# Placement of the MLP stages for the last super-tiles, loop trip counts on three engines, and extra TensorE work in the final step

A Trainium2 kernel in raw Bass, reviewed for correctness before it was run.

## The reference

~~~python
import numpy as np
import jax
import jax.numpy as jnp
def _softmax(x, axis=-1):
    return jax.nn.softmax(x, axis=axis)
def _gelu(x):
    return jax.nn.gelu(x, approximate=True)
def _silu(x):
    return jax.nn.silu(x)
def _sigmoid(x):
    return jax.nn.sigmoid(x)
def _layernorm(x, axis=-1, eps=1e-05):
    m = jnp.mean(x, axis=axis, keepdims=True)
    v = jnp.var(x, axis=axis, keepdims=True)
    return (x - m) / jnp.sqrt(v + eps)
def _scatter_add(tgt, idx, src, axis=0):
    return tgt.at[idx].add(src)
def _segment_sum(src, seg, n):
    return jax.ops.segment_sum(src, seg, n)
kernel_name = 'mk_dlrm_tower_d1_rec_r8_b14fba'
def setup_inputs(seed: int=0):
    np.random.seed(seed)
    _w = jnp.asarray
    def _rec_inputs():
        import jax
        import jax.numpy as jnp
        _tk = jax.random.key(seed)
        dense_ctx = jax.random.normal(jax.random.fold_in(_tk, 190), (2048, 16), jnp.float32)
        ids = jnp.stack([jax.random.randint(jax.random.fold_in(_tk, 200 + f), (2048,), 0, v, jnp.int32) for f, v in enumerate([12500, 12500, 12500, 1250, 12500, 12500, 12500, 125000, 12500, 1250, 1000, 1000, 1250, 1000, 1250, 1250, 1250, 12500, 1000, 12500, 12500, 125000, 1000, 1250, 1000, 1250, 1000, 1000, 12500, 12500, 1000, 12500])], axis=1)
        tbl_0 = 0.05 * jax.random.normal(jax.random.fold_in(_tk, 500 + 0), (12500, 64), jnp.float32)
        tbl_1 = 0.05 * jax.random.normal(jax.random.fold_in(_tk, 500 + 1), (12500, 64), jnp.float32)
        tbl_2 = 0.05 * jax.random.normal(jax.random.fold_in(_tk, 500 + 2), (12500, 64), jnp.float32)
        tbl_3 = 0.05 * jax.random.normal(jax.random.fold_in(_tk, 500 + 3), (1250, 64), jnp.float32)
        tbl_4 = 0.05 * jax.random.normal(jax.random.fold_in(_tk, 500 + 4), (12500, 64), jnp.float32)
        tbl_5 = 0.05 * jax.random.normal(jax.random.fold_in(_tk, 500 + 5), (12500, 64), jnp.float32)
        tbl_6 = 0.05 * jax.random.normal(jax.random.fold_in(_tk, 500 + 6), (12500, 64), jnp.float32)
        tbl_7 = 0.05 * jax.random.normal(jax.random.fold_in(_tk, 500 + 7), (125000, 64), jnp.float32)
        tbl_8 = 0.05 * jax.random.normal(jax.random.fold_in(_tk, 500 + 8), (12500, 64), jnp.float32)
        tbl_9 = 0.05 * jax.random.normal(jax.random.fold_in(_tk, 500 + 9), (1250, 64), jnp.float32)
        tbl_10 = 0.05 * jax.random.normal(jax.random.fold_in(_tk, 500 + 10), (1000, 64), jnp.float32)
        tbl_11 = 0.05 * jax.random.normal(jax.random.fold_in(_tk, 500 + 11), (1000, 64), jnp.float32)
        tbl_12 = 0.05 * jax.random.normal(jax.random.fold_in(_tk, 500 + 12), (1250, 64), jnp.float32)
        tbl_13 = 0.05 * jax.random.normal(jax.random.fold_in(_tk, 500 + 13), (1000, 64), jnp.float32)
        tbl_14 = 0.05 * jax.random.normal(jax.random.fold_in(_tk, 500 + 14), (1250, 64), jnp.float32)
        tbl_15 = 0.05 * jax.random.normal(jax.random.fold_in(_tk, 500 + 15), (1250, 64), jnp.float32)
        tbl_16 = 0.05 * jax.random.normal(jax.random.fold_in(_tk, 500 + 16), (1250, 64), jnp.float32)
        tbl_17 = 0.05 * jax.random.normal(jax.random.fold_in(_tk, 500 + 17), (12500, 64), jnp.float32)
        tbl_18 = 0.05 * jax.random.normal(jax.random.fold_in(_tk, 500 + 18), (1000, 64), jnp.float32)
        tbl_19 = 0.05 * jax.random.normal(jax.random.fold_in(_tk, 500 + 19), (12500, 64), jnp.float32)
        tbl_20 = 0.05 * jax.random.normal(jax.random.fold_in(_tk, 500 + 20), (12500, 64), jnp.float32)
        tbl_21 = 0.05 * jax.random.normal(jax.random.fold_in(_tk, 500 + 21), (125000, 64), jnp.float32)
        tbl_22 = 0.05 * jax.random.normal(jax.random.fold_in(_tk, 500 + 22), (1000, 64), jnp.float32)
        tbl_23 = 0.05 * jax.random.normal(jax.random.fold_in(_tk, 500 + 23), (1250, 64), jnp.float32)
        tbl_24 = 0.05 * jax.random.normal(jax.random.fold_in(_tk, 500 + 24), (1000, 64), jnp.float32)
        tbl_25 = 0.05 * jax.random.normal(jax.random.fold_in(_tk, 500 + 25), (1250, 64), jnp.float32)
        tbl_26 = 0.05 * jax.random.normal(jax.random.fold_in(_tk, 500 + 26), (1000, 64), jnp.float32)
        tbl_27 = 0.05 * jax.random.normal(jax.random.fold_in(_tk, 500 + 27), (1000, 64), jnp.float32)
        tbl_28 = 0.05 * jax.random.normal(jax.random.fold_in(_tk, 500 + 28), (12500, 64), jnp.float32)
        tbl_29 = 0.05 * jax.random.normal(jax.random.fold_in(_tk, 500 + 29), (12500, 64), jnp.float32)
        tbl_30 = 0.05 * jax.random.normal(jax.random.fold_in(_tk, 500 + 30), (1000, 64), jnp.float32)
        tbl_31 = 0.05 * jax.random.normal(jax.random.fold_in(_tk, 500 + 31), (12500, 64), jnp.float32)
        _rk = jax.random.fold_in(_tk, 7)
        W_top1 = 0.0441942 * jax.random.normal(jax.random.fold_in(_tk, 801), (512, 512), jnp.float32)
        W_top2 = 0.0441942 * jax.random.normal(jax.random.fold_in(_tk, 802), (512, 256), jnp.float32)
        W_top3 = 0.0625 * jax.random.normal(jax.random.fold_in(_tk, 803), (256, 1), jnp.float32)
        b_top1 = jnp.zeros((512,), jnp.float32)
        b_top2 = jnp.zeros((256,), jnp.float32)
        return (dense_ctx, ids, tbl_0, tbl_1, tbl_2, tbl_3, tbl_4, tbl_5, tbl_6, tbl_7, tbl_8, tbl_9, tbl_10, tbl_11, tbl_12, tbl_13, tbl_14, tbl_15, tbl_16, tbl_17, tbl_18, tbl_19, tbl_20, tbl_21, tbl_22, tbl_23, tbl_24, tbl_25, tbl_26, tbl_27, tbl_28, tbl_29, tbl_30, tbl_31, W_top1, b_top1, W_top2, b_top2, W_top3)
    dense_ctx, ids, tbl_0, tbl_1, tbl_2, tbl_3, tbl_4, tbl_5, tbl_6, tbl_7, tbl_8, tbl_9, tbl_10, tbl_11, tbl_12, tbl_13, tbl_14, tbl_15, tbl_16, tbl_17, tbl_18, tbl_19, tbl_20, tbl_21, tbl_22, tbl_23, tbl_24, tbl_25, tbl_26, tbl_27, tbl_28, tbl_29, tbl_30, tbl_31, W_top1, b_top1, W_top2, b_top2, W_top3 = _rec_inputs()
    def _L0_rec_setup():
        import jax, jax.numpy as jnp
        import numpy as np
        NUM_FIELDS = 32
        key = jax.random.key(seed)
        x = jax.random.normal(key, (2048, NUM_FIELDS, 64), dtype=jnp.float32)
        return {'x': x}
    _L0_rec_all = _L0_rec_setup()
    _L0_rec_in = {k: v for k, v in _L0_rec_all.items() if k in ()}
    del _L0_rec_all
    return {'dense_ctx': dense_ctx, 'ids': ids, 'tbl_0': tbl_0, 'tbl_1': tbl_1, 'tbl_2': tbl_2, 'tbl_3': tbl_3, 'tbl_4': tbl_4, 'tbl_5': tbl_5, 'tbl_6': tbl_6, 'tbl_7': tbl_7, 'tbl_8': tbl_8, 'tbl_9': tbl_9, 'tbl_10': tbl_10, 'tbl_11': tbl_11, 'tbl_12': tbl_12, 'tbl_13': tbl_13, 'tbl_14': tbl_14, 'tbl_15': tbl_15, 'tbl_16': tbl_16, 'tbl_17': tbl_17, 'tbl_18': tbl_18, 'tbl_19': tbl_19, 'tbl_20': tbl_20, 'tbl_21': tbl_21, 'tbl_22': tbl_22, 'tbl_23': tbl_23, 'tbl_24': tbl_24, 'tbl_25': tbl_25, 'tbl_26': tbl_26, 'tbl_27': tbl_27, 'tbl_28': tbl_28, 'tbl_29': tbl_29, 'tbl_30': tbl_30, 'tbl_31': tbl_31, 'W_top1': W_top1, 'b_top1': b_top1, 'W_top2': W_top2, 'b_top2': b_top2, 'W_top3': W_top3}
def reference(dense_ctx, ids, tbl_0, tbl_1, tbl_2, tbl_3, tbl_4, tbl_5, tbl_6, tbl_7, tbl_8, tbl_9, tbl_10, tbl_11, tbl_12, tbl_13, tbl_14, tbl_15, tbl_16, tbl_17, tbl_18, tbl_19, tbl_20, tbl_21, tbl_22, tbl_23, tbl_24, tbl_25, tbl_26, tbl_27, tbl_28, tbl_29, tbl_30, tbl_31, W_top1, b_top1, W_top2, b_top2, W_top3):
    import jax
    import jax.numpy as jnp
    def _L0_rec_ref(x):
        import jax, jax.numpy as jnp
        import numpy as np
        NUM_FIELDS = 32
        n = x.shape[1]
        gram = jnp.einsum('bnd,bmd->bnm', x, x)
        rows, cols = jnp.triu_indices(n, k=1)
        inner_product = gram[:, rows, cols][..., None]
        return inner_product
    e = jnp.stack([tbl_0[ids[:, 0]], tbl_1[ids[:, 1]], tbl_2[ids[:, 2]], tbl_3[ids[:, 3]], tbl_4[ids[:, 4]], tbl_5[ids[:, 5]], tbl_6[ids[:, 6]], tbl_7[ids[:, 7]], tbl_8[ids[:, 8]], tbl_9[ids[:, 9]], tbl_10[ids[:, 10]], tbl_11[ids[:, 11]], tbl_12[ids[:, 12]], tbl_13[ids[:, 13]], tbl_14[ids[:, 14]], tbl_15[ids[:, 15]], tbl_16[ids[:, 16]], tbl_17[ids[:, 17]], tbl_18[ids[:, 18]], tbl_19[ids[:, 19]], tbl_20[ids[:, 20]], tbl_21[ids[:, 21]], tbl_22[ids[:, 22]], tbl_23[ids[:, 23]], tbl_24[ids[:, 24]], tbl_25[ids[:, 25]], tbl_26[ids[:, 26]], tbl_27[ids[:, 27]], tbl_28[ids[:, 28]], tbl_29[ids[:, 29]], tbl_30[ids[:, 30]], tbl_31[ids[:, 31]]], axis=1)
    z = _L0_rec_ref(e)
    z = z.reshape(z.shape[0], -1)
    h = jnp.concatenate([z, dense_ctx], axis=1)
    h = jnp.maximum(h @ W_top1 + b_top1, 0.0)
    h = jnp.maximum(h @ W_top2 + b_top2, 0.0)
    y = h @ W_top3
    return y
_drawn_inputs = setup_inputs
def setup_inputs(seed=0):
    import zlib
    import numpy as np
    out = dict(_drawn_inputs(seed))
    spreads = {'b_top1': (0.0, 0.1), 'b_top2': (0.0, 0.1)}
    factors = {}
    for name, (base, spread) in spreads.items():
        noise = np.random.default_rng([zlib.crc32(name.encode()), seed]).standard_normal(out[name].shape)
        drawn = base * np.exp(spread * noise) if base else spread * noise
        out[name] = jnp.asarray(drawn.astype(out[name].dtype))
    for name, factor in factors.items():
        out[name] = (out[name] * factor).astype(out[name].dtype)
    return out
~~~

## The kernel before

This version passed the check below.

~~~python
from contextlib import ExitStack
import numpy as np
import concourse.bass as bass
from concourse import mybir
BATCH, FIELDS, DIM, DENSE = 2048, 32, 64, 16
HIDDEN1, HIDDEN2 = 512, 256
P = 128
TILES = 2
SUPER = TILES * P
SUPERS = BATCH // SUPER
HALF = FIELDS // 2
QUAD = P // FIELDS
QUADS = SUPER // QUAD
BATCH_Q = 8
GRAM_BATCHES = QUADS // BATCH_Q
GROUP_F = 4
GROUPS = FIELDS // GROUP_F
CHUNKS = HALF // QUAD
OT1, OT2 = HIDDEN1 // P, HIDDEN2 // P
VOCAB = [12500, 12500, 12500, 1250, 12500, 12500, 12500, 125000, 12500, 1250, 1000, 1000, 1250, 1000, 1250, 1250,
         1250, 12500, 1000, 12500, 12500, 125000, 1000, 1250, 1000, 1250, 1000, 1000, 12500, 12500, 1000, 12500]
LOOKED_UP = sorted(range(FIELDS), key=lambda f: (VOCAB[f], f))[:11]
GATHERED = [f for f in range(FIELDS) if f not in LOOKED_UP]
SLOT_FIELD = LOOKED_UP + GATHERED
UNITS = len(LOOKED_UP)
GATHERS_IN = [sum(slot >= UNITS for slot in range(g * GROUP_F, (g + 1) * GROUP_F)) for g in range(GROUPS)]
TP = 125
SPAN = [VOCAB[f] // TP for f in LOOKED_UP]
SPAN_MAX = max(SPAN)
assert max(VOCAB[f] for f in LOOKED_UP) < 2048
SPAN_AT = [sum(SPAN[:u]) for u in range(UNITS + 1)]
PARTS = 3
RING = 4
PIECES = [(0, 3), (3, 6), (6, 9), (9, UNITS)]
PIECE_OF = [p for p, (a, b) in enumerate(PIECES) for _ in range(a, b)]
TURN_UNITS = [[]] * 2 + [[u] for u in range(GROUPS - 2)]
GRAM_UNITS = [[u] for u in range(GROUPS - 2, UNITS)]
GRAM_UNITS += [[]] * (GRAM_BATCHES - len(GRAM_UNITS))
READY_MADE = 3
assert READY_MADE < RING and READY_MADE <= PIECES[0][1] and not any(GRAM_UNITS[GRAM_BATCHES - READY_MADE + 1:])
CONVERT_BEFORE = range(GRAM_BATCHES - len(PIECES), GRAM_BATCHES)
assert not any(GRAM_UNITS[CONVERT_BEFORE[0] + 2:])
SP_MOVES = 3
LAYER1_BEFORE, LAYER2_BEFORE, LAYER3_BEFORE = (4, 5), 6, 7
EMPTY = 2 * GROUPS
GRAM_EMPTY = 2
Y_EMPTY = 2
def slot_meaning():
    pair = {}
    for a in range(FIELDS):
        for b in range(a + 1, FIELDS):
            pair[a, b] = len(pair)
    rows = np.zeros((P, CHUNKS), np.int64)
    second = np.zeros((FIELDS, HALF), np.int32)
    for n in range(FIELDS):
        for j in range(HALF):
            second[n, j] = j <= n if n < HALF else n - HALF < j
            other = HALF + j if second[n, j] else j
            if n == HALF + j:
                row = len(pair) + j
            else:
                row = pair[tuple(sorted((SLOT_FIELD[n], SLOT_FIELD[other])))]
            rows[(j // CHUNKS) * FIELDS + n, j % CHUNKS] = row
    assert sorted(rows.ravel()) == list(range(HIDDEN1))
    return rows, np.tile(second, (QUAD, QUAD))
def build(nc, ids, tables, dense, w1, b1, w2, b2, w3, identity, second, looked_ids, first_rows, out):
    fp32, i32, bf16, fp16 = mybir.dt.float32, mybir.dt.int32, mybir.dt.bfloat16, mybir.dt.float16
    ALU, ACT, AX = mybir.AluOpType, mybir.ActivationFunctionType, mybir.AxisListType
    ids_v = ids.rearrange("(s t p) f -> s p t f", t=TILES, p=P)
    ctx = ExitStack()
    with ctx:
        def sb(name, shape, dt):
            return ctx.enter_context(nc.sbuf_tensor(name, shape, dt))
        def ps(name, shape, dt):
            return ctx.enter_context(nc.psum_tensor(name, shape, dt))
        def sem(name):
            return ctx.enter_context(nc.semaphore(name))
        index = sb("index", [P, 2, TILES, FIELDS], i32)
        rows = sb("rows", [P, 2, FIELDS, TILES, DIM], fp32)
        emb_t = sb("emb_t", [P, P, FIELDS], fp32)
        folded = sb("folded", [P, 2, QUAD, HALF, QUADS], fp32)
        pairs = sb("pairs", [P, 2, QUAD, CHUNKS, QUADS], fp32)
        h1 = sb("h1", [P, OT1, SUPER], fp32)
        h2 = sb("h2", [P, OT2, SUPER], fp32)
        y = sb("y", [1, BATCH], fp32)
        w1_sb = sb("w1_sb", [P, CHUNKS, HIDDEN1], fp32)
        w2_sb = sb("w2_sb", [P, OT1, HIDDEN2], fp32)
        w3_sb = sb("w3_sb", [P, OT2], fp32)
        b1_sb = sb("b1_sb", [P, OT1], fp32)
        b2_sb = sb("b2_sb", [P, OT2], fp32)
        ident_sb = sb("ident_sb", [P, P], fp32)
        second_sb = sb("second_sb", [P, QUAD * HALF], i32)
        split_sb = sb("split_sb", [TP, SPAN_AT[-1], PARTS, DIM], bf16)
        first_sb = sb("first_sb", [TP, len(PIECES)], fp32)
        ids32 = sb("ids32", [TP, UNITS, SUPER], i32)
        place = sb("place", [TP, UNITS, SUPER], fp16)
        onehot = sb("onehot", [TP, RING, SPAN_MAX, SUPER], bf16)
        spare = [emb_t[0:TP].rearrange("p b f -> p (b f)"), folded[0:TP, 1].rearrange("p i j q -> p (i j q)")]
        per_spare = (UNITS + 1) // 2
        whole = [spare[u // per_spare][:, (SPAN_AT[u] - SPAN_AT[u - u % per_spare]) * DIM:
                                       (SPAN_AT[u + 1] - SPAN_AT[u - u % per_spare]) * DIM] for u in range(UNITS)]
        residue = [h1[0:TP].rearrange("p o b -> p (o b)"), pairs[0:TP, 0].rearrange("p i j q -> p (i j q)")]
        turn_ps = ps("turn_ps", [P, 2, GROUP_F, P], fp32)
        gram_ps = ps("gram_ps", [P, 2, TILES, BATCH_Q // TILES, 2, QUAD * HALF], fp32)
        mlp_ps = ps("mlp_ps", [P, 2, 2, SUPER], fp32)
        turn_bank = [mlp_ps[:, h].rearrange("p a b -> p (a b)").rearrange("p (k b) -> p k b", k=GROUP_F)
                     for h in range(2)] + [turn_ps[:, 0], turn_ps[:, 1]]
        index_loaded = [sem("index_loaded_even"), sem("index_loaded_odd")]
        rows_landed = [[sem(f"rows_landed_{p}_{g}") for g in range(GROUPS)] for p in range(2)]
        weights_loaded = sem("weights_loaded")
        ident_loaded = sem("ident_loaded")
        second_loaded = sem("second_loaded")
        turned = sem("turned")
        turned_drained = sem("turned_drained")
        turned_by_dve = sem("turned_by_dve")
        gram_ready = sem("gram_ready")
        first_copied = sem("first_copied")
        second_copied = sem("second_copied")
        pairs_moved = sem("pairs_moved")
        moved_by_pool = sem("moved_by_pool")
        dense_placed = [sem("dense_placed_even"), sem("dense_placed_odd")]
        layer1_ready = sem("layer1_ready")
        h1_ready = sem("h1_ready")
        layer2_ready = sem("layer2_ready")
        h2_ready = sem("h2_ready")
        layer3_ready = sem("layer3_ready")
        y_ready = sem("y_ready")
        y_stored = sem("y_stored")
        whole_loaded = [sem(f"whole_loaded_{u}") for u in range(UNITS)]
        first_loaded = sem("first_loaded")
        ids32_loaded = sem("ids32_loaded")
        ids_converted = sem("ids_converted")
        high_split = sem("high_split")
        high_taken = sem("high_taken")
        middle_split = sem("middle_split")
        table_split = sem("table_split")
        onehot_ready = sem("onehot_ready")
        lookup_ready = sem("lookup_ready")
        looked_up = sem("looked_up")
        gathers_begun = sem("gathers_begun")
        folds_begun = sem("folds_begun")
        block = ctx.enter_context(nc.Block())
        ids_v = ids.rearrange("(s t p) f -> s p t f", t=TILES, p=P)
        WEIGHTS = 5
        def move_cells(engine, i, jq, parity):
            return engine.dma_start(pairs[FIELDS * jq:FIELDS * (jq + 1), parity, i],
                                    folded[FIELDS * i:FIELDS * (i + 1), parity, i, CHUNKS * jq:CHUNKS * (jq + 1), :])
        @block.sync
        def _(sp):
            sp.dma_start(index[:, 0], ids_v[0]).then_inc(index_loaded[0], 16)
            sp.dma_start(index[:, 1], ids_v[1]).then_inc(index_loaded[1], 16)
            sp.dma_start(first_sb[:], first_rows).then_inc(first_loaded, 16)
            for u, f in enumerate(LOOKED_UP):
                sp.dma_start(whole[u], tables[f].rearrange("(p c) d -> p (c d)", p=TP)).then_inc(whole_loaded[u], 16)
                if u == 1:
                    sp.dma_start(ids32[:], looked_ids[0:1].to_broadcast([TP, UNITS, SUPER])).then_inc(ids32_loaded, 16)
            sp.dma_start(ident_sb[:], identity).then_inc(ident_loaded, 16)
            sp.dma_start(second_sb[:], second).then_inc(second_loaded, 16)
            for to, of in ((w1_sb, w1), (b1_sb, b1), (w2_sb, w2), (b2_sb, b2), (w3_sb, w3)):
                sp.dma_start(to[:], of).then_inc(weights_loaded, 16)
            def rearrange_pairs(s, parity, own=QUAD):
                sp.wait_ge(second_copied, GRAM_EMPTY + GRAM_BATCHES * (s + 1))
                for i in range(own):
                    for jq in range(QUAD):
                        move_cells(sp, i, jq, parity).then_inc(pairs_moved, 16)
                sp.wait_ge(pairs_moved, 16 * QUAD * QUAD * s + 16 * QUAD * own)
                if own < QUAD:
                    sp.wait_ge(moved_by_pool, 16 * QUAD * (QUAD - own))
                for jj in range(CHUNKS):
                    sp.dma_start(pairs[HALF + jj:P:FIELDS + CHUNKS, parity, :, jj, :],
                                 dense[s].rearrange("(a b) (i q) -> b a i q", b=CHUNKS, i=QUAD)[jj]
                                 ).then_inc(dense_placed[parity], 16)
            def refill_index(s, parity):
                sp.wait_ge(turned, GROUPS * (s - 1))
                sp.dma_start(index[:, parity], ids_v[s]).then_inc(index_loaded[parity], 16)
            def refill_ids32(s):
                sp.wait_ge(ids_converted, len(PIECES) * s)
                sp.dma_start(ids32[:], looked_ids[bass.ds(s, 1)].to_broadcast([TP, UNITS, SUPER])
                             ).then_inc(ids32_loaded, 16)
            refill_ids32(1)
            with sp.Fori(0, SUPERS // 2 - 1) as pair:
                refill_index(2 * pair + 2, 0)
                refill_ids32(2 * pair + 2)
                rearrange_pairs(2 * pair, 0)
                refill_index(2 * pair + 3, 1)
                refill_ids32(2 * pair + 3)
                rearrange_pairs(2 * pair + 1, 1)
            refill_ids32(SUPERS)
            rearrange_pairs(SUPERS - 2, 0)
            rearrange_pairs(SUPERS - 1, 1, own=SP_MOVES)
            sp.wait_ge(y_ready, Y_EMPTY + SUPERS)
            sp.dma_start(out.rearrange("b o -> o b"), y[:]).then_inc(y_stored, 16)
            sp.wait_ge(y_stored, 16)
        @block.gpsimd
        def _(pool):
            def gather(s, parity, turn):
                pool.wait_ge(index_loaded[parity], 16 * (turn + 1))
                pool.wait_ge(turned_drained, EMPTY + GROUPS * (s - 1))
                pool.sem_inc(gathers_begun, 1)
                for slot in range(UNITS, FIELDS):
                    f = SLOT_FIELD[slot]
                    for t in range(TILES):
                        nc.gpsimd.indirect_dma_start(
                            rows[:, parity, slot, t, :], None, tables[f][:, :],
                            bass.IndirectOffsetOnAxis(index[:, parity, t, f:f + 1], 0),
                        ).then_inc(rows_landed[parity][slot // GROUP_F], 16)
            with pool.Fori(0, SUPERS // 2) as pair:
                gather(2 * pair, 0, pair)
                gather(2 * pair + 1, 1, pair)
            pool.wait_ge(second_copied, GRAM_EMPTY + GRAM_BATCHES * SUPERS)
            for i in range(SP_MOVES, QUAD):
                for jq in range(QUAD):
                    move_cells(pool, i, jq, 1).then_inc(moved_by_pool, 16)
        @block.tensor
        def _(pe):
            def transpose_group(s, parity, turn, g, banks):
                if g == 0:
                    pe.wait_ge(looked_up, UNITS * (s + 1))
                if GATHERS_IN[g]:
                    pe.wait_ge(rows_landed[parity][g], 16 * TILES * GATHERS_IN[g] * (turn + 1))
                if g == 1:
                    pe.wait_ge(y_ready, Y_EMPTY + s - (1 if banks == 2 else 2))
                if g >= banks and banks == 2:
                    pe.wait_ge(turned_drained, EMPTY + GROUPS * s + g - 1)
                elif g >= banks:
                    if g % 2:
                        pe.wait_ge(turned_by_dve, (g - 1) // 2 - 1)
                    else:
                        pe.wait_ge(turned_drained, EMPTY + GROUPS * s + g // 2 - 1)
                for k in range(GROUP_F):
                    last = nc.tensor.transpose(turn_bank[g % banks][:, k, :],
                                               rows[:, parity, GROUP_F * g + k].rearrange("p t d -> p (t d)"), ident_sb[:])
                last.then_inc(turned, 1)
            def look_up(s, u, first=False):
                n = UNITS * s + u
                if first:
                    pe.wait_ge(table_split, u + 1)
                if u >= 2:
                    pe.wait_ge(looked_up, n - 1)
                pe.wait_ge(onehot_ready, n + 1)
                for t in range(TILES):
                    for c in range(SPAN[u]):
                        last = nc.tensor.matmul(
                            turn_ps[:, u % 2].rearrange("p k b -> p (k b)")[:, t * PARTS * DIM:(t + 1) * PARTS * DIM],
                            onehot[:, u % RING, c, P * t:P * (t + 1)],
                            split_sb[:, SPAN_AT[u] + c].rearrange("p a d -> p (a d)"),
                            start=(c == 0), stop=(c == SPAN[u] - 1))
                last.then_inc(lookup_ready, 1)
            def gram_batch(s, k):
                pe.wait_ge(second_copied, GRAM_EMPTY + GRAM_BATCHES * s + k - 1)
                for u in range(BATCH_Q):
                    quad = BATCH_Q * k + u
                    t, q = u % TILES, (BATCH_Q * k + u) // TILES
                    e = emb_t[DIM * t:DIM * (t + 1), QUAD * q:QUAD * (q + 1), :]
                    last = nc.tensor.matmul(gram_ps[:, k % 2, t, u // TILES].rearrange("p h ij -> p (h ij)"),
                                            e.rearrange("p b f -> p (b f)"),
                                            e.rearrange("p b (h j) -> p h b j", h=2),
                                            start=True, stop=True)
                last.then_inc(gram_ready, 1)
            def layer1_tile(s, o, parity, turn):
                if o == 0:
                    pe.wait_ge(dense_placed[parity], 16 * CHUNKS * (turn + 1))
                if o == OT1 // 2:
                    pe.wait_ge(y_ready, Y_EMPTY + s)
                for jj in range(CHUNKS):
                    last = nc.tensor.matmul(mlp_ps[:, o // 2, o % 2, :], w1_sb[:, jj, P * o:P * (o + 1)],
                                            pairs[:, parity, :, jj, :], start=(jj == 0), stop=(jj == CHUNKS - 1))
                if o % 2:
                    last.then_inc(layer1_ready, 1)
            def layer2(s):
                for o in range(OT2):
                    for k in range(OT1):
                        if o == 0 and k != 1:
                            pe.wait_ge(h1_ready, OT1 * s + max(k + 1, 2))
                        last = nc.tensor.matmul(mlp_ps[:, 0, o, :], w2_sb[:, k, P * o:P * (o + 1)], h1[:, k, :],
                                                start=(k == 0), stop=(k == OT1 - 1))
                last.then_inc(layer2_ready, 1)
            def layer3(s):
                for k in range(OT2):
                    pe.wait_ge(h2_ready, OT2 * s + k + 1)
                    last = nc.tensor.matmul(mlp_ps[0:1, 1, 0, :], w3_sb[:, k:k + 1], h2[:, k, :],
                                            start=(k == 0), stop=(k == OT2 - 1))
                last.then_inc(layer3_ready, 1)
            def step(s, parity, turn, mlp=True, ahead=True):
                for g in range(GROUPS):
                    if ahead:
                        for u in TURN_UNITS[g]:
                            look_up(s + 1, u)
                    if not ahead and g == GROUPS - 2:
                        pe.wait_ge(turned_drained, EMPTY + GROUPS * s + g // 2)
                        for o in range(OT1):
                            if o == OT1 // 2:
                                pe.wait_ge(turned_by_dve, g // 2)
                            layer1_tile(s - 2, o, parity, turn - 1)
                    if not ahead and g == GROUPS - 1:
                        layer2(s - 2)
                    transpose_group(s, parity, turn, g, 2 if ahead else 4)
                if not ahead:
                    layer3(s - 2)
                for k in range(GRAM_BATCHES):
                    if ahead:
                        for u in GRAM_UNITS[k]:
                            look_up(s + 1, u)
                    if k == 0:
                        if ahead:
                            pe.wait_ge(turned_drained, EMPTY + GROUPS * (s + 1))
                        else:
                            pe.wait_ge(turned_drained, EMPTY + GROUPS * s + GROUPS // 2)
                            pe.wait_ge(turned_by_dve, GROUPS // 2)
                    if mlp and k in LAYER1_BEFORE:
                        for o in range(OT1 // 2):
                            layer1_tile(s - 1, OT1 // 2 * LAYER1_BEFORE.index(k) + o, 1 - parity, turn - 1 + parity)
                    if mlp and k == LAYER2_BEFORE:
                        layer2(s - 1)
                    if mlp and k == LAYER3_BEFORE:
                        layer3(s - 1)
                    gram_batch(s, k)
            for u in range(UNITS):
                look_up(0, u, first=True)
            pe.wait_ge(ident_loaded, 16)
            step(0, 0, 0, mlp=False)
            pe.wait_ge(weights_loaded, 16 * WEIGHTS)
            with pe.Fori(0, SUPERS // 2 - 2) as pair:
                step(2 * pair + 1, 1, pair)
                step(2 * pair + 2, 0, pair + 1)
            step(SUPERS - 3, 1, SUPERS // 2 - 2)
            step(SUPERS - 2, 0, SUPERS // 2 - 1, mlp=False)
            step(SUPERS - 1, 1, SUPERS // 2 - 1, mlp=False, ahead=False)
            for s in (SUPERS - 2, SUPERS - 1):
                for o in range(OT1):
                    layer1_tile(s, o, s % 2, s // 2)
                layer2(s)
                layer3(s)
        def drain_turned(engine, copy, done, s, g, banks):
            engine.wait_ge(turned, GROUPS * s + g + 1)
            copy(emb_t[:, :, GROUP_F * g:GROUP_F * (g + 1)].rearrange("p b f -> p f b"),
                 turn_bank[g % banks]).then_inc(done, 1)
        def part(u, which):
            return split_sb[:, SPAN_AT[u]:SPAN_AT[u + 1], which, :]
        def table_rows(u, flat):
            return flat[:, 0:SPAN[u] * DIM].rearrange("p (c d) -> p c d", d=DIM)
        @block.scalar
        def _(act):
            act.sem_inc(turned_drained, EMPTY)
            def layer1_half(s, half):
                act.wait_ge(layer1_ready, 2 * s + half + 1)
                for o in (2 * half, 2 * half + 1):
                    nc.scalar.activation(h1[:, o, :], mlp_ps[:, half, o % 2, :], ACT.Relu,
                                         bias=b1_sb[:, o:o + 1]).then_inc(h1_ready, 1)
            def convert(s, piece):
                if piece == 0:
                    act.wait_ge(ids32_loaded, 16 * (s + 1))
                us = slice(*PIECES[piece])
                nc.scalar.activation(place[:, us, :], ids32[:, us, :], ACT.Identity,
                                     bias=first_sb[:, piece:piece + 1]).then_inc(ids_converted, 1)
            def layer2_drain(s):
                act.wait_ge(layer2_ready, s + 1)
                for o in range(OT2):
                    nc.scalar.activation(h2[:, o, :], mlp_ps[:, 0, o, :], ACT.Relu,
                                         bias=b2_sb[:, o:o + 1]).then_inc(h2_ready, 1)
            def step(s, parity, mlp=True, ahead=True):
                for g in range(0, GROUPS, 1 if ahead else 2):
                    if not ahead and g == GROUPS - 2:
                        layer1_half(s - 2, 0)
                        layer1_half(s - 2, 1)
                    drain_turned(act, nc.scalar.copy, turned_drained, s, g, 2 if ahead else 4)
                if not ahead:
                    layer2_drain(s - 2)
                for k in range(GRAM_BATCHES):
                    if mlp and k in LAYER1_BEFORE:
                        layer1_half(s - 1, LAYER1_BEFORE.index(k))
                    if mlp and k == LAYER2_BEFORE:
                        layer2_drain(s - 1)
                    if ahead and k in CONVERT_BEFORE:
                        convert(s + 2, CONVERT_BEFORE.index(k))
                    act.wait_ge(gram_ready, GRAM_BATCHES * s + k + 1)
                    nc.scalar.copy(folded[:, parity, :, :, BATCH_Q * k:BATCH_Q * (k + 1)].rearrange("p i j (q t) -> p t q (i j)", t=TILES),
                                   gram_ps[:, k % 2, :, :, 0, :]).then_inc(first_copied, 1)
            def high(u):
                act.wait_ge(whole_loaded[u], 16)
                nc.scalar.copy(part(u, 0), table_rows(u, whole[u])).then_inc(high_split, 1)
            def middle(u):
                act.wait_ge(high_taken, u + 1)
                nc.scalar.copy(part(u, 1), table_rows(u, residue[u % 2])).then_inc(middle_split, 1)
            high(0)
            high(1)
            act.wait_ge(first_loaded, 16)
            for piece in range(len(PIECES)):
                convert(0, piece)
            for u in range(UNITS):
                middle(u)
                if u + 2 < UNITS:
                    high(u + 2)
            for piece in range(len(PIECES)):
                if piece == len(PIECES) - 1:
                    act.wait_ge(onehot_ready, UNITS)
                convert(1, piece)
            step(0, 0, mlp=False)
            act.wait_ge(weights_loaded, 16 * WEIGHTS)
            with act.Fori(0, SUPERS // 2 - 2) as pair:
                step(2 * pair + 1, 1)
                step(2 * pair + 2, 0)
            step(SUPERS - 3, 1)
            step(SUPERS - 2, 0, mlp=False)
            step(SUPERS - 1, 1, mlp=False, ahead=False)
            for s in (SUPERS - 2, SUPERS - 1):
                layer1_half(s, 0)
                layer1_half(s, 1)
                layer2_drain(s)
        @block.vector
        def _(dve):
            dve.sem_inc(second_copied, GRAM_EMPTY)
            dve.sem_inc(y_ready, Y_EMPTY)
            def layer3_drain(s):
                dve.wait_ge(layer3_ready, s + 1)
                nc.vector.tensor_copy(y[:, bass.ds(s * SUPER, SUPER)].rearrange("o (t q i) -> o i q t", i=QUAD, t=TILES),
                                      mlp_ps[0:1, 1, 0, :].rearrange("o (i q t) -> o i q t", i=QUAD, t=TILES)).then_inc(y_ready, 1)
            def make_onehot(s, u):
                dve.wait_ge(ids_converted, len(PIECES) * s + PIECE_OF[u] + 1)
                for c in range(SPAN[u]):
                    last = nc.vector.tensor_scalar(onehot[:, u % RING, c, :], place[:, u, :],
                                                   float(c), None, ALU.is_equal)
                last.then_inc(onehot_ready, 1)
            def add_parts(s, u, parity):
                dve.wait_ge(lookup_ready, UNITS * s + u + 1)
                nc.vector.reduce_sum(
                    rows[:, parity, u, :, :],
                    turn_ps[:, u % 2].rearrange("p k b -> p (k b)")[:, 0:TILES * PARTS * DIM]
                    .rearrange("p (t a d) -> p t d a", t=TILES, a=PARTS), AX.X).then_inc(looked_up, 1)
            def follow(s, units, parity):
                for u in units:
                    add_parts(s, u, parity)
                    if u + READY_MADE < UNITS:
                        make_onehot(s, u + READY_MADE)
            def step(s, parity, mlp=True, ahead=True):
                if not ahead:
                    for g in range(1, GROUPS, 2):
                        drain_turned(dve, nc.vector.tensor_copy, turned_by_dve, s, g, 4)
                    layer3_drain(s - 2)
                if ahead:
                    for g in range(GROUPS):
                        follow(s + 1, TURN_UNITS[g], 1 - parity)
                for k in range(GRAM_BATCHES):
                    if ahead:
                        follow(s + 1, GRAM_UNITS[k], 1 - parity)
                        if k >= GRAM_BATCHES - READY_MADE:
                            make_onehot(s + 2, k - (GRAM_BATCHES - READY_MADE))
                    if mlp and k == LAYER3_BEFORE:
                        layer3_drain(s - 1)
                    dve.wait_ge(first_copied, GRAM_BATCHES * s + k + 1)
                    dve.sem_inc(folds_begun, 1)
                    nc.vector.copy_predicated(
                        folded[:, parity, :, :, BATCH_Q * k:BATCH_Q * (k + 1)].rearrange("p i j (q t) -> p t q (i j)", t=TILES),
                        second_sb[:].unsqueeze(1).unsqueeze(1).to_broadcast([P, TILES, BATCH_Q // TILES, QUAD * HALF]),
                        gram_ps[:, k % 2, :, :, 1, :]).then_inc(second_copied, 1)
            def take_high(u):
                if u >= 2:
                    dve.wait_ge(table_split, u - 1)
                dve.wait_ge(high_split, u + 1)
                nc.vector.tensor_tensor(table_rows(u, residue[u % 2]), table_rows(u, whole[u]), part(u, 0),
                                        ALU.subtract).then_inc(high_taken, 1)
            def low(u):
                dve.wait_ge(middle_split, u + 1)
                nc.vector.tensor_tensor(part(u, 2), table_rows(u, residue[u % 2]), part(u, 1),
                                        ALU.subtract).then_inc(table_split, 1)
            take_high(0)
            for u in range(UNITS):
                if u >= RING:
                    add_parts(0, u - RING, 0)
                make_onehot(0, u)
                if u + 1 < UNITS:
                    take_high(u + 1)
                low(u)
            for u in range(UNITS - RING, UNITS):
                add_parts(0, u, 0)
            for u in range(READY_MADE):
                make_onehot(1, u)
            dve.wait_ge(second_loaded, 16)
            step(0, 0, mlp=False)
            with dve.Fori(0, SUPERS // 2 - 2) as pair:
                step(2 * pair + 1, 1)
                step(2 * pair + 2, 0)
            step(SUPERS - 3, 1)
            step(SUPERS - 2, 0, mlp=False)
            step(SUPERS - 1, 1, mlp=False, ahead=False)
            layer3_drain(SUPERS - 2)
            layer3_drain(SUPERS - 1)
def kernel(**inputs):
    import concourse.bacc as bacc
    from concourse.bass_utils import run_bass_kernel_spmd
    nc = bacc.Bacc("TRN2", target_bir_lowering=False, num_devices=1)
    arrays = {}
    def given(name, a):
        a = np.ascontiguousarray(a)
        arrays[name] = a
        return nc.dram_tensor(name, a.shape, mybir.dt.from_np(a.dtype), kind="ExternalInput").ap()
    rows, second = slot_meaning()
    x = {k: np.asarray(v) for k, v in inputs.items()}
    ids = given("ids", x["ids"])
    tables = [given(f"tbl_{f}", x[f"tbl_{f}"]) for f in range(FIELDS)]
    dense = given("dense", x["dense_ctx"].reshape(SUPERS, TILES, P // QUAD, QUAD, DENSE).transpose(0, 4, 3, 2, 1)
                  .reshape(SUPERS, DENSE, SUPER))
    w1 = given("w1", x["W_top1"][rows])
    b1 = given("b1", x["b_top1"].reshape(OT1, P).T)
    w2 = given("w2", x["W_top2"].reshape(OT1, P, HIDDEN2).transpose(1, 0, 2))
    b2 = given("b2", x["b_top2"].reshape(OT2, P).T)
    w3 = given("w3", x["W_top3"].reshape(OT2, P).T)
    identity = given("identity", np.eye(P, dtype=np.float32))
    second = given("second", second)
    looked_ids = x["ids"][:, LOOKED_UP].reshape(SUPERS, SUPER, UNITS).transpose(0, 2, 1)
    looked_ids = given("looked_ids", np.concatenate([looked_ids, looked_ids[-1:]]))
    first_rows = given("first_rows", np.stack([-SPAN[a] * np.arange(TP, dtype=np.float32) for a, _ in PIECES], axis=1))
    out = nc.dram_tensor("out", (BATCH, 1), mybir.dt.float32, kind="ExternalOutput").ap()
    build(nc, ids, tables, dense, w1, b1, w2, b2, w3, identity, second, looked_ids, first_rows, out)
    return run_bass_kernel_spmd(nc, [arrays], core_ids=[0]).results[0]["out"]
~~~

## The change

The change lets every step from 1 to 6 run the MLP of the super-tile before it, so all six fit one three-trip loop and the peeled steps 5 and 6 disappear. The last step no longer carries an MLP inside its transposes; the tail still computes super-tiles 6 and 7. In place of the removed work, TensorE issues throwaway identity transposes into an idle Gram bank, so that its clock stays at the full rate before the last Gram batches.

~~~diff
--- before.py
+++ after.py
@@ -218,9 +218,9 @@
                     pe.wait_ge(looked_up, UNITS * (s + 1))
                 if GATHERS_IN[g]:
                     pe.wait_ge(rows_landed[parity][g], 16 * TILES * GATHERS_IN[g] * (turn + 1))
                 if g == 1:
-                    pe.wait_ge(y_ready, Y_EMPTY + s - (1 if banks == 2 else 2))
+                    pe.wait_ge(y_ready, Y_EMPTY + s - 1)
                 if g >= banks and banks == 2:
                     pe.wait_ge(turned_drained, EMPTY + GROUPS * s + g - 1)
                 elif g >= banks:
                     if g % 2:
@@ -280,24 +280,22 @@
                     pe.wait_ge(h2_ready, OT2 * s + k + 1)
                     last = nc.tensor.matmul(mlp_ps[0:1, 1, 0, :], w3_sb[:, k:k + 1], h2[:, k, :],
                                             start=(k == 0), stop=(k == OT2 - 1))
                 last.then_inc(layer3_ready, 1)
+            def stay_warm(products):
+                for _ in range(products):
+                    nc.tensor.transpose(gram_ps[:, 0, 0].rearrange("p u h ij -> p (u h ij)")[:, 0:P], ident_sb[:], ident_sb[:])
             def step(s, parity, turn, mlp=True, ahead=True):
                 for g in range(GROUPS):
                     if ahead:
                         for u in TURN_UNITS[g]:
                             look_up(s + 1, u)
-                    if not ahead and g == GROUPS - 2:
-                        pe.wait_ge(turned_drained, EMPTY + GROUPS * s + g // 2)
-                        for o in range(OT1):
-                            if o == OT1 // 2:
-                                pe.wait_ge(turned_by_dve, g // 2)
-                            layer1_tile(s - 2, o, parity, turn - 1)
                     if not ahead and g == GROUPS - 1:
-                        layer2(s - 2)
+                        pe.wait_ge(second_copied, GRAM_EMPTY + GRAM_BATCHES * s)
+                        stay_warm(32)
                     transpose_group(s, parity, turn, g, 2 if ahead else 4)
                 if not ahead:
-                    layer3(s - 2)
+                    stay_warm(10)
                 for k in range(GRAM_BATCHES):
                     if ahead:
                         for u in GRAM_UNITS[k]:
                             look_up(s + 1, u)
@@ -319,13 +317,11 @@
                 look_up(0, u, first=True)
             pe.wait_ge(ident_loaded, 16)
             step(0, 0, 0, mlp=False)
             pe.wait_ge(weights_loaded, 16 * WEIGHTS)
-            with pe.Fori(0, SUPERS // 2 - 2) as pair:
+            with pe.Fori(0, SUPERS // 2 - 1) as pair:
                 step(2 * pair + 1, 1, pair)
                 step(2 * pair + 2, 0, pair + 1)
-            step(SUPERS - 3, 1, SUPERS // 2 - 2)
-            step(SUPERS - 2, 0, SUPERS // 2 - 1, mlp=False)
             step(SUPERS - 1, 1, SUPERS // 2 - 1, mlp=False, ahead=False)
             for s in (SUPERS - 2, SUPERS - 1):
                 for o in range(OT1):
                     layer1_tile(s, o, s % 2, s // 2)
@@ -359,14 +355,9 @@
                     nc.scalar.activation(h2[:, o, :], mlp_ps[:, 0, o, :], ACT.Relu,
                                          bias=b2_sb[:, o:o + 1]).then_inc(h2_ready, 1)
             def step(s, parity, mlp=True, ahead=True):
                 for g in range(0, GROUPS, 1 if ahead else 2):
-                    if not ahead and g == GROUPS - 2:
-                        layer1_half(s - 2, 0)
-                        layer1_half(s - 2, 1)
                     drain_turned(act, nc.scalar.copy, turned_drained, s, g, 2 if ahead else 4)
-                if not ahead:
-                    layer2_drain(s - 2)
                 for k in range(GRAM_BATCHES):
                     if mlp and k in LAYER1_BEFORE:
                         layer1_half(s - 1, LAYER1_BEFORE.index(k))
                     if mlp and k == LAYER2_BEFORE:
@@ -396,13 +387,11 @@
                     act.wait_ge(onehot_ready, UNITS)
                 convert(1, piece)
             step(0, 0, mlp=False)
             act.wait_ge(weights_loaded, 16 * WEIGHTS)
-            with act.Fori(0, SUPERS // 2 - 2) as pair:
+            with act.Fori(0, SUPERS // 2 - 1) as pair:
                 step(2 * pair + 1, 1)
                 step(2 * pair + 2, 0)
-            step(SUPERS - 3, 1)
-            step(SUPERS - 2, 0, mlp=False)
             step(SUPERS - 1, 1, mlp=False, ahead=False)
             for s in (SUPERS - 2, SUPERS - 1):
                 layer1_half(s, 0)
                 layer1_half(s, 1)
@@ -435,9 +424,8 @@
             def step(s, parity, mlp=True, ahead=True):
                 if not ahead:
                     for g in range(1, GROUPS, 2):
                         drain_turned(dve, nc.vector.tensor_copy, turned_by_dve, s, g, 4)
-                    layer3_drain(s - 2)
                 if ahead:
                     for g in range(GROUPS):
                         follow(s + 1, TURN_UNITS[g], 1 - parity)
                 for k in range(GRAM_BATCHES):
@@ -476,13 +464,11 @@
             for u in range(READY_MADE):
                 make_onehot(1, u)
             dve.wait_ge(second_loaded, 16)
             step(0, 0, mlp=False)
-            with dve.Fori(0, SUPERS // 2 - 2) as pair:
+            with dve.Fori(0, SUPERS // 2 - 1) as pair:
                 step(2 * pair + 1, 1)
                 step(2 * pair + 2, 0)
-            step(SUPERS - 3, 1)
-            step(SUPERS - 2, 0, mlp=False)
             step(SUPERS - 1, 1, mlp=False, ahead=False)
             layer3_drain(SUPERS - 2)
             layer3_drain(SUPERS - 1)
 def kernel(**inputs):
~~~

## The check

The check is the build for the chip, then a run in the instruction-level simulator with its race detector on. The run must end, and the outputs must be finite and agree with the reference within bounds. The ways it can end:

A. it passes
B. a data race: two accesses to the same memory (SBUF, PSUM or DRAM) that nothing orders, a PSUM bank conflict among them
C. a semaphore race: a wait that different increments can meet, or an increment or clear that is not ordered with a wait and can change what the wait sees
D. deadlock or hang: instructions wait on each other for ever, whether the build finds the cycle, the simulator stops, or the run times out
E. NaN or inf turns up in an output or on the way
F. wrong values: finite, but they differ from the reference by more than the check allows
G. a read of memory that was never written or still holds another tile's data, or an access out of bounds
H. the build refuses the kernel: no space, an operand or instruction that the hardware rules do not allow, or a check of the builder such as low-precision accumulation
I. the chip stops the program with an error

## The review, before the run

Constants used below: SUPERS 8, GROUPS 8, GRAM_BATCHES 8, UNITS 11, OT1 4, CHUNKS 4.

**Coverage of the MLP.** `Fori(0, SUPERS // 2 - 1)` gives pairs 0 to 2, which are steps 1 to 6, on PE, ACT and DVE alike. With `mlp=True` they handle super-tiles 0 to 5, and the tail handles 6 and 7. Each super-tile occurs once, in the same order on all three engines. So `layer1_ready` (2 per super-tile), `h1_ready` (4), `layer2_ready`, `h2_ready` (2) and `layer3_ready` match their absolute waits.

**Turn arguments.** In step 6 parity is 0 and turn is 3. `layer1_tile(s - 1, ..., 1 - parity, turn - 1 + parity)` becomes super-tile 5, parity 1, turn 2. It waits for `dense_placed[1]` at 16·4·3 = 192, the third odd placement. SP issues that in its pair 2 and needs only step 5's folds and earlier conversions, so there is no cycle. `convert(8)` comes behind `refill_ids32(SUPERS)`, which comes later in SP's order, as before.

**`y_ready`.** In step 7 the wait is now 2 + 7 − 1 = 8. Drains 0 to 5 have run by the end of step 6, so the count is 2 + 6 = 8. That protects `mlp_ps[:, 1]` before transpose group 1. Tail super-tile 6 waits for 8 and super-tile 7 waits for 9, which `layer3_drain(6)` supplies.

**`mlp_ps` half 0 in step 7.** Group 0 overwrites layer 2's output of super-tile 5. PE has already passed `h2_ready` 12 in `layer3(5)`, so ACT has read it.

**Four-bank transposes in step 7.** Groups 4 and 6 wait for one and two even drains, and groups 5 and 7 for one and two DVE drains. `k == 0` waits for all four of each, which covers both the Gram reads of `emb_t` and the tail's reuse of `mlp_ps`. `turn_ps` is free because `looked_up` 88 is awaited at group 0.

**`stay_warm`, the least trusted place.** It writes columns 0 to 127 of `gram_ps[:, 0, 0]`, one 512-column fp32 bank.
- Before the first 32 products PE waits for `second_copied` at 2 + 56 = 58, meaning all of step 6's folds. DVE waits for `first_copied` before each fold, so ACT's reads are covered too.
- DVE reaches 58 before its step 7 drains, so this wait depends on nothing later in PE.
- Nobody touches `gram_ps` again until `gram_ready` of step 7, so the 10 later products need no further wait and share no bank with a reader.
- Gram product `u = 0` has `start=True` and rewrites exactly those 128 columns. PE writes land in program order (the Trainium skill's PSUM page), and the increment on the batch's last matmul covers them.
- `ident_sb` is loaded and awaited. The operands are 128×128 fp32 with fp32 output, as in the existing transposes. Using it as both operands only reads it twice.

**`folded` reuse.** Step 7 rewrites parity 1, which SP moved for super-tile 5. ACT's `layer1_half(5, ...)` in step 6 waits on `layer1_ready`. That follows PE's `dense_placed` wait, which follows SP's `pairs_moved` wait, so the reuse is ordered.

**`pairs` reuse.** Super-tile 7's moves wait for `second_copied` 66. That comes after PE's layer 1 of super-tile 5 in step 6, through `gram_ready`. The pool's share waits for the same value.

**`h1` and `h2`.** Each new ACT write follows a `layer2_ready` or `layer1_ready` wait issued after the previous PE reads.

**Lookup pipeline.** Steps 5 and 6 already ran with `ahead=True`, so the `onehot` ring, `place`, `ids32` and the extra `looked_ids` row keep their counts. Gathers wait for at most 16 + 48 on `turned_drained`, which step 5 supplies.

**Numerics.** No product, dtype or order of accumulation that reaches the output has changed. Throwaway results never leave PSUM.

The residual doubt is whether the race detector or builder objects to repeated PE overwrites without an intervening read. Accumulation groups already write the same region repeatedly from PE without a semaphore.

Chances: A 91%, B 3%, C 1%, D 2%, E 0.5%, F 1%, G 0.5%, H 0.7%, I 0.3%.

Forecast: A.

## The result

The version passed the check.

## Which parts matter

Each of these was run through the same check:

- the change without its part at lines 222 to 222 (from `pe.wait_ge(y_ready, Y_EMPTY + s - (1 if banks == 2 else 2))`) of the kernel before: failed with a data race ("PsumBankConflict: PSUM bank conflict (core 0): DVE READ(mlp_ps) and the earlier PE WRITE(mlp_ps) both use PSUM bank 7, partitions 0-31, and nothing orders them: the earlier instruction is PE instruction #2308 and engine DVE is only synchronized with PE instructions through #2292. Two engines may not access one 2048-byte PSUM bank within the same 32-partition quadrant at the same time, reads included and whether or not their bytes overlap (here partitions 0-127 on PE and 0-0 on DVE): the bank is one single-ported RAM per partition and the hardware does no")
- the change without its part at lines 289 to 327 (from `if not ahead and g == GROUPS - 2:`) of the kernel before: deadlocked ("DeadlockException: Deadlock detected! / simulate(): machine quiescent with 42 timeline(s) still parked — deadlock: /   core 0 I-214: parked on SemWait { wait: SyncWait { sync_type: semaphore, id: 126, ant_name: Some("second_copied"), wait_mode: sem_ge_imm, wait_value: Some(58), wait_reg: None }, receive_overhead_ns: 0 }")
- the change without its part at lines 363 to 368 (from `if not ahead and g == GROUPS - 2:`) of the kernel before: failed with a data race ("PsumBankConflict: PSUM bank conflict (core 0): Activation READ(mlp_ps) and the earlier PE WRITE(mlp_ps) both use PSUM bank 7, partitions 0-31, and nothing orders them: the earlier instruction is PE instruction #2324 and engine Activation is only synchronized with PE instructions through #2320. Two engines may not access one 2048-byte PSUM bank within the same 32-partition quadrant at the same time, reads included and whether or not their bytes overlap (here partitions 0-127 on PE and 0-127 on Activation): the bank is one single-ported RAM per partition a")

## Why

The MLP of super-tile 5 moved from step 7 to step 6. Its producers, consumers and guards had to move together, and the runs with one part left out test three of those pieces.

**The `y_ready` wait before transpose group 1 of step 7.** This group writes `turn_bank[1]`, which is `mlp_ps[:, 1]`. DVE's `layer3_drain(5)` reads that same bank, now at `k == 7` of step 6. The wait `Y_EMPTY + s - 1` is 2 + 7 − 1 = 8, which the initial 2 and six drains (0 to 5) supply.

The old value for four banks was 7, which drain 4 already meets. `looked_up` 88 is reached at `k = 4` of DVE's step 6, before the drain. The last Gram batch of step 6 waits only for `second_copied` 56, the fold of `k = 5`. So nothing else PE has waited for covers drain 5.

The run without this line failed with a bank 7 conflict. Its numbers can be counted. Through step 6 PE issues:
- 8·184 = 1472 lookup products (`SPAN` sums to 92, times two tiles);
- 7·32 = 224 transposes;
- 7·64 = 448 Gram products;
- 6·26 = 156 MLP products.

That is 2300 in all. `layer3(5)` ends at 2292, before the last 8 Gram products, and group 1 of step 7 ends at 2308. Both figures stand in the message.

**One schedule on PE and ACT.** In step 6 ACT waits in `layer1_half(5, 0)` for `layer1_ready` 11, before its first copy of `k = 4`. With PE's part left out, PE has issued only 10 by then, and its next layer 1 stands in step 7.
- ACT stops at `k = 4` with `first_copied` at 52.
- DVE stops waiting for 53, with `second_copied` at 54.
- PE passes batch 5 and stops before batch 6 of step 6, which needs 55.

ACT waits for PE's layer 1, PE for DVE's fold, and DVE for ACT's copy. The run deadlocked. The printed wait for 58 matches SP's `rearrange_pairs(SUPERS - 2, 0)`, a victim of the cycle. The message does not name the engine, so this rests on the counts. In the full change all three engines run the same three loop trips.

**No second drain left on ACT.** Waits are absolute, so a leftover `layer1_half(s - 2, 1)` in step 7 finds `layer1_ready` 12 already reached and reads at once. With ACT's block kept, that read of bank 7 met a PE write. ACT was ordered after #2320, the end of group 4, and the write was #2324, the end of group 5. Group 5 goes to `turn_bank[1]` again. So the duplicated consumer here is not held back by its wait; it reads a bank with a new owner.

**The new products.** `stay_warm` writes `gram_ps[:, 0, 0]`, last read in batch 6 of step 6. `pe.wait_ge(second_copied, GRAM_EMPTY + GRAM_BATCHES * s)` is 58, all of step 6's folds. Each fold follows ACT's copy. The first Gram product of step 7 overwrites the same 128 columns with `start=True`.

**Not settled.** Not run: the change without the 58 wait alone, without DVE's parts, or without ACT's loop part. The 58 wait may be spare: group 5 already waits for `turned_by_dve` 1, and DVE issues that drain after all of step 6's folds. Whether the detector accepts DVE order alone was not run. Nothing shown says whether the change saves time.

## On a chip

The pass says nothing about whether `stay_warm` keeps the TensorE clock up. It issues transposes, and the Trainium skill's page "TensorE: Matmul & The Clock Gate" states that transpose mode does not count as PE-busy in the same way and that the full rate does not engage for it. The benefit is therefore doubtful on a chip, while the results do not depend on it; no chip run is shown.

## The review in hindsight

The forecast was right. Two steps decided it. The first was the equal trip and super-tile count on the three engines: "Each super-tile occurs once, in the same order on all three engines". The second was the `y_ready` sum that gave 8. The run without PE's part, the run with ACT's old block kept and the run with the old `y_ready` value show that both steps carry weight.

The review did not work out what the old value 7 would have let through, so it shows the wait to be reachable and sufficient but does not show that 8 was needed. It named `stay_warm` as the least trusted place, and no run shown tests that place alone. It also did not say that group 5's `turned_by_dve` wait already comes after step 6's folds in DVE order.

## What to carry to other kernels

When a pipeline stage moves to another step, move its producer, its consumer and every wait that guards its buffer together, and recount each absolute semaphore value at the first reuse. A producer left behind on one engine gave a deadlock, while a consumer left in two places gave a race, because its wait was already met. A guard that was one count too low raced too, so check both that a wait can be reached and that its count covers the last access it guards against.
